# A change to a kernel

A Trainium2 kernel in raw Bass. Each change is traced through the code before it is run; then its result is given, and at the end why.

## The inputs

From the reference program:

~~~python
kernel_name = 'mk_decoder_postln_d2_seqx_r4_f7ab2e'
~~~

The reference program's inputs, by name, type and shape:

~~~text
x: float32 [8, 256, 512]
ctx_2048: float32 [8, 256, 512]
L0_attn_Wq: float32 [512, 512]
L0_attn_Wk: float32 [512, 512]
L0_attn_Wv: float32 [512, 512]
L0_attn_Wo: float32 [512, 512]
L0_xattn_ssm_kernel: float32 [32, 512]
L0_xattn_D: float32 [32]
L0_ffn_weight: float32 [512, 512]
L0_ffn_norm_weight: float32 [512]
L1_attn_Wqkv: float32 [8192, 512]
L1_attn_Wz: float32 [4096, 512]
L1_attn_Wb: float32 [32, 512]
L1_attn_Wa: float32 [32, 512]
L1_attn_conv_w: float32 [8192, 4]
L1_attn_dt_bias: float32 [32]
L1_attn_A_log: float32 [32]
L1_attn_norm_w: float32 [128]
L1_attn_Wout: float32 [512, 4096]
L1_xattn_decay: float32 [1, 16, 1]
L1_ffn_W1: float32 [2048, 512]
L1_ffn_W2: float32 [512, 2048]
~~~

## The kernel

This version passes the check below. Parts that the changes do not touch are left out, as marked.

~~~python
import numpy as np
from contextlib import ExitStack
import concourse.bass as bass
from concourse import mybir
F32 = mybir.dt.float32
F16 = mybir.dt.float16
BF16 = mybir.dt.bfloat16
ALU = mybir.AluOpType
ACT = mybir.ActivationFunctionType
AX = mybir.AxisListType
ENG = mybir.EngineType
P = 128
B, S, D = 8, 256, 512
TOK = B * S
NT = TOK // P
KC = D // P
class Signal:
    def __init__(self, sem, per=0, step=1):
        self.sem, self.per, self.step = sem, per, step
    def at(self, k, unit=0):
        return unit * (self.per * self.step) + k * self.step
# ... lines 22 to 26 left out
class Parts:
# ... lines 28 to 34 left out
    def sb(self, name, shape, dt=F32):
        return self.ctx.enter_context(self.nc.sbuf_tensor(f"{self.stage}_{name}", shape, dt))
    def banks(self):
        return [self.ctx.enter_context(self.nc.psum_tensor(f"{self.stage}_bank{i}", [P, 512], F32))
# ... lines 39 to 46 left out
        self.loaded = {name: pt.counter(name + "_loaded", 0, 16) for name, _, _, _ in loads}
# ... lines 48 to 72 left out
def norm_stage(nc, X, name, guarded=False, square=None, product=None):
    with ExitStack() as ctx:
        pt = Parts(nc, name, ctx)
        sb = pt.sb
        st, mv = sb("st", [P, NT, 6]), sb("mv", [P, NT, 2])
        var, rs, t = sb("var", [P, NT]), sb("rs", [P, NT]), sb("t", [P, NT])
        nb = sb("nb", [P, NT])
        M, iM, ov = sb("M", [P, NT]), sb("iM", [P, NT]), sb("ov", [P, NT])
        mxs, gd, sca = pt.counter("max"), pt.counter("guard"), pt.counter("scaled")
        shift, sact, moved = pt.counter("shift"), pt.counter("scaled_act"), pt.counter("moments_act")
        by_act = NT if product else BY_ACT
        turned, multiplied = pt.counter("turned"), pt.counter("multiplied")
        if product:
            (ahead, ident), bank = product, pt.banks()
            R = ahead.to["R"]
        SA = STATS_BY_ACT
        junk, sm = sb("junk", [P, SA, D]), sb("sums", [P, 3, SA])
# ... lines 90 to 93 left out
        def _(dve):
# ... lines 95 to 141 left out
            if square is not None:
                ve.tensor_tensor(t[:, :], rs[:, :], rs[:, :], ALU.mult).then_inc(newton.sem, 1)
                dve.wait_ge(newton.sem, newton.at(4))
                ve.tensor_tensor(square[:, :], t[:, :], mv[:, :, 1], ALU.mult).then_inc(newton.sem, 1)
            ve.scalar_tensor_tensor(nb[:, :], mv[:, :, 0], -1.0, rs[:, :], ALU.mult, ALU.mult)\
                .then_inc(shift.sem, 1)
# ... lines 148 to 155 left out
        if product:
            @block.tensor
            def _(pe):
                pe.wait_ge(ahead.loaded["R"].sem, ahead.loaded["R"].at(1))
# ... lines 160 to 167 left out
        def _(act):
            nc.scalar.preload_act_table_set("natural_log_exp_and_others")
            if guarded:
                act.wait_ge(gd.sem, gd.at(2))
                for i in range(SA):
                    nc.scalar.activation(X[:, i, :], X[:, i, :], ACT.Copy, scale=iM[:, i:i + 1]).then_inc(sact.sem, 1)
# ... lines 174 to 179 left out
            nc.scalar.activation(sm[:, 1, :], sm[:, 0, :], ACT.Copy, scale=-1.0 / D).then_inc(squares.sem, 1)
            act.wait_ge(squares.sem, squares.at(1))
            for i in range(SA):
                nc.scalar.activation(junk[:, i, :], X[:, i, :], ACT.Square, bias=sm[:, 1, i:i + 1],
                                     accum_out=sm[:, 2, i:i + 1]).then_inc(squares.sem, 1)
            act.wait_ge(ve_.sem, ve_.at(1))
            nc.scalar.activation(t[:, :], var[:, :], ACT.Ln).then_inc(tab.sem, 1)
            act.wait_ge(tab.sem, tab.at(1))
            nc.scalar.activation(rs[:, :], t[:, :], ACT.Exp, scale=-0.5).then_inc(tab.sem, 1)
            act.wait_ge(shift.sem, shift.at(1))
            for i in range(by_act):
                nc.scalar.activation(X[:, i, :], X[:, i, :], ACT.Identity, bias=nb[:, i:i + 1],
                                     scale=rs[:, i:i + 1]).then_inc(out.sem, 1)
# ... lines 193 to 197 left out
def attn_uses():
    ahead = ["q0", "k0", "v0", "v1", "q1", "k1", "q2", "k2", "q3", "k3"]
# ... lines 200 to 208 left out
def attn_stage(nc, X, consts, ahead, x_dram, xT, WqT, WkT, WvT, WoT, ctxT, dec, decayed):
    with ExitStack() as ctx:
        pt = Parts(nc, "attn", ctx)
        sb, counter = pt.sb, pt.counter
# ... lines 213 to 217 left out
        SC = float(HD) ** -0.5
        W = {n: sb("w" + n, [P, KC, D]) for n in "qkv"}
        W["o"] = W["q"]
        Wh, Wl = ({n: sb(f"w{n}{part}", [P, KC, D], F16) for n in "qkvo"} for part in "hl")
        xt = sb("xt", [P, 2, KC, S])
# ... lines 223 to 225 left out
        ib, mneg = sb("ib", [P, P], BF16), sb("mneg", [P, 3, P], BF16)
        mx, nm = sb("mx", [P, 2, 2, 4]), sb("nm", [P, 2, 2, 4])
        rs, ri = sb("rs", [P, 2, 2, 4]), sb("ri", [P, 2, 4])
# ... lines 229 to 240 left out
        st, mv = sb("st", [P, NT, 6]), sb("mv", [P, NT, 2])
        var, rn, tn, nb = (sb(n, [P, NT]) for n in ("var", "rn", "tn", "nb"))
# ... lines 243 to 249 left out
        wo, add = counter("wout"), counter("added")
# ... lines 251 to 261 left out
        def _(sp):
            sp.dma_start(xt[:, 0, :, :], xT[:, :, 0:S]).then_inc(load[0].sem, 16)
            for n, src in zip("qkv", (WqT, WkT, WvT)):
                sp.dma_start(W[n][:, :, :], src).then_inc(wl[n].sem, 16)
            sp.dma_start(xt[:, 1, :, :], xT[:, :, S:2 * S]).then_inc(load[1].sem, 16)
# ... lines 267 to 270 left out
            def x_load(n):
                sp.wait_ge(xls.sem, xls.at(n - 1))
                sp.dma_start(xt[:, n % 2, :, :], xT[:, :, n * S:(n + 1) * S]).then_inc(load[n % 2].sem, 16)
# ... lines 274 to 295 left out
        def _(pool):
            gp = nc.gpsimd
            gp.memset(mneg[:, :, :], 0.0).then_inc(cst.sem, 1)
            gp.tensor_copy(ib[:, :], ident[:, :]).then_inc(cst.sem, 1)
# ... lines 300 to 420 left out
        def _(act):
            se = nc.scalar
            se.preload_act_table_set("natural_log_exp_and_others")
            def weight_high(n):
                act.wait_ge(wl[n].sem, wl[n].at(1))
                se.activation(flat(Wh[n][:, :, :]), flat(W[n][:, :, :]), ACT.Copy, scale=WS).then_inc(wh[n].sem, 1)
            def x_high(n):
# ... lines 428 to 430 left out
                se.activation(flat(x16[:, n % 2, :, :]), flat(xt[:, n % 2, :, :]), ACT.Copy).then_inc(xhs.sem, 1)
            def take(i):
# ... lines 433 to 443 left out
                se.activation(dst, src, ACT.Copy, scale=1.0 / WS).then_inc(pc.sem, 1)
            def exps(j):
# ... lines 446 to 448 left out
                for r in range(4):
                    se.activation(pr[:, j % 2, r, P:3 * P], sc4[:, r, P:3 * P], ACT.Exp, bias=nm[:, j % 2, 1, r:r + 1],
                                  scale=SC, accum_out=rs[:, j % 2, 1, r:r + 1])
                    last = se.activation(pr[:, j % 2, r, 0:P], sc4[:, r, 0:P], ACT.Exp,
                                         bias=nm[:, j % 2, 0, r:r + 1], scale=SC,
                                         accum_out=rs[:, j % 2, 0, r:r + 1])
                last.then_inc(ex.sem, 1)
            def acopy(j):
                act.wait_ge(av.sem, av.at(j + 1))
                se.activation(ah[:, j % KC, :], vb[:, 0:S], ACT.Copy).then_inc(ahs.sem, 1)
            def ctx_square(p):
                act.wait_ge(cload[p % 2].sem, cload[p % 2].at(p // 2 + 1))
                se.activation(ctx2[:, p % 2, :], ctx2[:, p % 2, :], ACT.Square).then_inc(csq.sem, 1)
# ... lines 462 to 467 left out
            def norm_root(n):
                t = slice(2 * n, 2 * n + 2)
                act.wait_ge(vars_.sem, vars_.at(n + 1))
                se.activation(tn[:, t], var[:, t], ACT.Ln).then_inc(ln.sem, 1)
                act.wait_ge(ln.sem, ln.at(n + 1))
                se.activation(rn[:, t], tn[:, t], ACT.Exp, scale=-0.5).then_inc(root.sem, 1)
# ... lines 474 to 508 left out
        def _(dve):
            ve = nc.vector
            def reciprocals(j):
# ... lines 512 to 514 left out
                ve.reciprocal(ri[:, :, :], rs[:, j % 2, :, :]).then_inc(rec.sem, 1)
            def maxima(j):
                dve.wait_ge(sc.sem, sc.at(j + 1))
                ve.tensor_reduce(mx[:, j % 2, 1, :], sc4[:, :, P:3 * P], AX.X, ALU.max).then_inc(mxs.sem, 1)
                ve.tensor_reduce(mx[:, j % 2, 0, :], sc4[:, :, 0:P], AX.X, ALU.max).then_inc(mxs.sem, 1)
                dve.wait_ge(mxs.sem, mxs.at(2 * j + 2))
                ve.tensor_scalar(nm[:, j % 2, :, :], mx[:, j % 2, :, :], -SC, None, ALU.mult).then_inc(nms.sem, 1)
# ... lines 522 to 530 left out
            def x_low(n):
                dve.wait_ge(xhs.sem, xhs.at(n + 1))
                ve.tensor_tensor(flat(xlow[:, n % 2, :, :]), flat(xt[:, n % 2, :, :]), flat(x16[:, n % 2, :, :]),
                                 ALU.subtract).then_inc(xls.sem, 1)
            def alow(j):
                dve.wait_ge(ahs.sem, ahs.at(j + 1))
                ve.tensor_tensor(al[:, j % KC, :], vb[:, 0:S], ah[:, j % KC, :], ALU.subtract).then_inc(als.sem, 1)
# ... lines 538 to 557 left out
            def norm_stats(n):
                for i in (2 * n, 2 * n + 1):
                    dve.wait_ge(add.sem, add.at(i + 1))
                    ve.bn_stats(st[:, i, :], X[:, i, :]).then_inc(stats.sem, 1)
                for i in (2 * n, 2 * n + 1):
                    dve.wait_ge(stats.sem, stats.at(i + 1))
                    ve.bn_aggr(mv[:, i, :], st[:, i, :]).then_inc(mom.sem, 1)
                dve.wait_ge(mom.sem, mom.at(2 * n + 2))
                t = slice(2 * n, 2 * n + 2)
                ve.tensor_scalar(var[:, t], mv[:, t, 1], 1e-5, None, ALU.add).then_inc(vars_.sem, 1)
# ... lines 568 to 610 left out
CH, HR = 32, 8
HW = 12
# ... lines 613 to 616 left out
def conv_stage(nc, X, consts, ahead, kpad, dskip, kp_dram, chunks, ternary, wscales):
    with ExitStack() as ctx:
        pt = Parts(nc, "conv", ctx)
        sb, counter = pt.sb, pt.counter
        bank = pt.banks()
        ident = consts["ident"]
        C = ahead.to["C"]
# ... lines 624 to 635 left out
        kadd, xt, xc = counter("kadd"), counter("xt"), counter("xc")
# ... lines 637 to 639 left out
        wf = sb("wf", [P, 3, D])
        wt = spare[:, 0:D].bitcast(BF16).rearrange("p (a d) -> p a d", a=2)
# ... lines 642 to 662 left out
        def toeplitz(h):
            return bass.AP(kp_dram.tensor, h * PADK, [[1, P], [1, D]])
# ... lines 665 to 700 left out
        def _(pool):
# ... lines 702 to 709 left out
            pool.wait_ge(ahead.loaded["C"].sem, ahead.loaded["C"].at(1))
            pool.wait_ge(zero.sem, zero.at(1))
            pool.wait_ge(xc.sem, xc.at(KC * 4))
# ... lines 713 to 742 left out
        def _(pe):
            te = nc.tensor
            for j in range(KC * 4):
                kc, tg = j // 4, j % 4
                if j >= 4:
                    pe.wait_ge(xc.sem, xc.at(j - 3))
# ... lines 749 to 751 left out
                last.then_inc(xt.sem, 1)
# ... lines 753 to 777 left out
        def _(act):
            for j in range(KC * 4):
                kc, tg = j // 4, j % 4
                act.wait_ge(xt.sem, xt.at(j + 1))
                dst = xT[:, kc, :].rearrange("p (t r) -> p t r", r=HW)[:, tg * 64:(tg + 1) * 64, :]
                src = bank[j % 4][:, :].rearrange("p (t r) -> p t r", r=HR)
                nc.scalar.activation(dst[:, :, 0:HR], src, ACT.Copy)
                nc.scalar.activation(dst[:, :, HR:HW], src[:, :, 0:HW - HR], ACT.Copy).then_inc(xc.sem, 1)
            act.sem_inc(g["yc"].sem, 2 * g["yc"].per)
            def weight_sum(c):
# ... lines 788 to 792 left out
                nc.scalar.activation(wt[:, c % 2, :], wf[:, c % 3, :], ACT.Abs, accum_out=wpart[:, c:c + 1])\
                    .then_inc(wused.sem, 1)
            def weight_totals():
                act.wait_ge(wused.sem, wused.at(NC_))
                for m in range(3):
                    if m:
                        act.wait_ge(wsum.sem, wsum.at(m))
                    nc.scalar.activation(wt[:, 0, 0:len(of[m])], wpart[:, of[m][0]:of[m][-1] + 1], ACT.Identity,
                                         accum_out=wtot[:, 0, m:m + 1]).then_inc(wsum.sem, 1)
            def weight_ternary(c):
# ... lines 803 to 808 left out
                nc.scalar.activation(wf[:, n % 3, :], wf[:, n % 3, :], ACT.Identity, bias=magic[:, 0:1],
                                     scale=wscale[:, 1, m:m + 1]).then_inc(wround.sem, 1)
# ... lines 811 to 813 left out
                nc.scalar.activation(wt[:, c % 2, :], wf[:, n % 3, :], ACT.Sign, bias=magic[:, 1:2])\
                    .then_inc(wused.sem, 1)
            for h in range(CH):
                act.wait_ge(g["mm"].sem, g["mm"].at(1, h + 2))
                act.wait_ge(g["pp"].sem, g["pp"].at(3, h))
                nc.scalar.activation(ys[:, h % 2, :], bank[4 * (h % 2)][:, 0:PAIRS], ACT.Copy)\
# ... lines 820 to 827 left out
        def _(dve):
            ve = nc.vector
            dve.wait_ge(xc.sem, xc.at(KC * 4))
# ... lines 831 to 862 left out
            for m in range(3):
                size = len(of[m]) * P * D
# ... lines 865 to 875 left out
def ffn0_stage(nc, X, consts, ahead, normw, square):
    with ExitStack() as ctx:
        pt = Parts(nc, "ffn0", ctx)
        sb, counter = pt.sb, pt.counter
        bank = pt.banks()
        ident = consts["ident"]
        wq, wscale = ahead.to["W"], ahead.to["scale"]
        gam = sb("gam", [P, D])
        xn = sb("xn", [P, NT, D])
        v, t, r = (sb(n, [P, NT]) for n in ("v", "t", "r"))
        mx = sb("mx", [P, NT])
        sc = sb("sc", [P, 8])
        xq = sb("xq", [P, 4, D], BF16)
        xqT = sb("xqT", [P, 4, KC, P], BF16)
        ib = sb("ib", [P, P], BF16)
        ld = counter("load", 0, 16)
        names = ("v", "tab", "nt", "xn", "xg", "mx", "gm", "sc", "q1", "q2", "tr", "tc", "mm", "add", "ib")
# ... lines 893 to 898 left out
        def _(pool):
            gp = nc.gpsimd
            gp.tensor_copy(ib[:, :], ident[:, :]).then_inc(g["ib"].sem, 1)
            pool.wait_ge(g["mx"].sem, g["mx"].at(NT + 1))
            gp.partition_all_reduce(sc[:, 1:2], sc[:, 0:1], P, bass.bass_isa.ReduceOp.max).then_inc(g["gm"].sem, 1)
        @block.scalar
        def _(act):
            s_ = nc.scalar
            s_.preload_act_table_set("natural_log_exp_and_others")
            act.wait_ge(g["v"].sem, g["v"].at(1))
            s_.activation(t[:, :], v[:, :], ACT.Ln).then_inc(g["tab"].sem, 1)
            act.wait_ge(g["tab"].sem, g["tab"].at(1))
            s_.activation(r[:, :], t[:, :], ACT.Exp, scale=-0.5).then_inc(g["tab"].sem, 1)
            for i in range(NT):
# ... lines 913 to 915 left out
                s_.activation(xqT[:, i % 4, :, :].rearrange("p a b -> p (a b)"),
                              bank[i % 2][:, 0:256].bitcast(BF16), ACT.Copy).then_inc(g["tc"].sem, 1)
        @block.vector
        def _(dve):
# ... lines 920 to 932 left out
            for i in range(NT):
                dve.wait_ge(g["xn"].sem, g["xn"].at(i + 1))
                ve.tensor_reduce(mx[:, i:i + 1], xn[:, i, :], AX.X, ALU.max, apply_absolute_value=True)\
                    .then_inc(g["mx"].sem, 1)
            dve.wait_ge(g["mx"].sem, g["mx"].at(NT))
            ve.tensor_reduce(sc[:, 0:1], mx[:, :], AX.X, ALU.max).then_inc(g["mx"].sem, 1)
# ... lines 939 to 943 left out
            dve.wait_ge(ahead.loaded["scale"].sem, ahead.loaded["scale"].at(1))
# ... lines 945 to 948 left out
            def quantise(i):
# ... lines 950 to 954 left out
                ve.tensor_scalar(xq[:, i % 4, :], xn[:, i, :], MAGIC, 127.0, ALU.subtract, ALU.min).then_inc(g["q2"].sem, 1)
# ... lines 956 to 962 left out
                                            ALU.add).then_inc(g["add"].sem, 1)
        @block.tensor
        def _(pe):
            te = nc.tensor
            pe.wait_ge(g["ib"].sem, g["ib"].at(1))
            for i in range(NT + 1):
                if i < NT:
# ... lines 970 to 972 left out
                    for kc in range(KC):
                        last = te.transpose(bank[i % 2][:, kc * 64:(kc + 1) * 64].bitcast(BF16),
                                            xq[:, i % 4, kc * P:(kc + 1) * P], ib[:, :])
                    last.then_inc(g["tr"].sem, 1)
                j = i - 1
                if j >= 0:
                    pe.wait_ge(g["tc"].sem, g["tc"].at(j + 1))
                    pe.wait_ge(ahead.loaded["W"].sem, ahead.loaded["W"].at(1))
                    if j >= 4:
                        pe.wait_ge(g["add"].sem, g["add"].at(j - 3))
                    for kc in range(KC):
                        last = te.matmul(bank[4 + j % 4][:, :], xqT[:, j % 4, kc, :], wq[:, kc, :], start=(kc == 0),
                                         stop=(kc == KC - 1))
                    last.then_inc(g["mm"].sem, 1)
def ffn1_stage(nc, X, consts, ahead, mv):
    with ExitStack() as ctx:
        pt = Parts(nc, "ffn1", ctx)
        sb, counter = pt.sb, pt.counter
        bank = pt.banks()
        ident = consts["ident"]
        FF = ahead.to["W1"].shape[2]
        FC = FF // P
        NB = FF // 512
        w1q, w2q, wscale = ahead.to["W1"], ahead.to["W2"], ahead.to["scale"]
        ib = sb("ib", [P, P], BF16)
        mx, inv, tok = (sb(n, [P, 2, NT]) for n in ("mx", "inv", "tok"))
# ... lines 999 to 1011 stand in the diff
            gp.tensor_copy(ib[:, :], ident[:, :]).then_inc(g["ib"].sem, 1)
        @block.scalar
        def _(act):
            s_ = nc.scalar
            s_.preload_act_table(ACT.Silu)
            def up(t):
                for n in range(NB):
                    act.wait_ge(g["m1"].sem, g["m1"].at(n + 1, t))
                    if t >= 2 and n == 0:
                        act.wait_ge(g["hq"].sem, g["hq"].at(2, t - 2))
                    s_.activation(h[:, t % 2, n * 512:(n + 1) * 512], bank[n][:, :], ACT.Silu,
                                  scale=tok[:, 0, t:t + 1]).then_inc(g["sl"].sem, 1)
            def xcopy(t):
                act.wait_ge(g["xt"].sem, g["xt"].at(1, t))
                if t >= 2:
                    act.wait_ge(g["m1"].sem, g["m1"].at(4, t - 2))
# ... lines 1028 to 1046 stand in the diff
            def scales(part, t, src, m, sig):
                k = 0
                ve.tensor_scalar(mx[:, part, t:t + 1], mx[:, part, t:t + 1], 1e-5, 1.0 / 127.0, ALU.max, ALU.mult)\
                    .then_inc(sig.sem, 1)
                dve.wait_ge(sig.sem, sig.at(1, t))
                ve.reciprocal(inv[:, part, t:t + 1], mx[:, part, t:t + 1]).then_inc(sig.sem, 1)
                ve.tensor_scalar(tok[:, part, t:t + 1], mx[:, part, t:t + 1], wscale[:, 0, m + 1:m + 2],
                                 None, ALU.mult).then_inc(sig.sem, 1)
                dve.wait_ge(sig.sem, sig.at(3, t))
            def quantise_x(t):
                ve.tensor_reduce(mx[:, 0, t:t + 1], X[:, t, :], AX.X, ALU.max, apply_absolute_value=True)\
                    .then_inc(g["mx"].sem, 1)
                dve.wait_ge(g["mx"].sem, g["mx"].at(1, t))
                scales(0, t, None, 0, g["inv"])
                xx = xf[:, t % 2, :]
                ve.tensor_scalar(xx, X[:, t, :], inv[:, 0, t:t + 1], MAGIC, ALU.mult, ALU.add)\
                    .then_inc(g["x1"].sem, 1)
                dve.wait_ge(g["x1"].sem, g["x1"].at(1, t))
                if t >= 2:
                    dve.wait_ge(g["xt"].sem, g["xt"].at(1, t - 2))
                ve.tensor_scalar(xq[:, t % 2, :], xx, MAGIC, 127.0, ALU.subtract, ALU.min).then_inc(g["x1"].sem, 1)
            def quantise_h(t):
                dve.wait_ge(g["sl"].sem, g["sl"].at(4, t))
                hh = h[:, t % 2, :]
                ve.tensor_reduce(mx[:, 1, t:t + 1], hh, AX.X, ALU.max, apply_absolute_value=True)\
                    .then_inc(g["hx"].sem, 1)
                dve.wait_ge(g["hx"].sem, g["hx"].at(1, t))
                scales(1, t, None, 1, g["hs"])
                ve.tensor_scalar(hh, hh, inv[:, 1, t:t + 1], MAGIC, ALU.mult, ALU.add).then_inc(g["hq"].sem, 1)
                dve.wait_ge(g["hq"].sem, g["hq"].at(1, t))
# ... lines 1077 to 1102 stand in the diff
            pe.wait_ge(g["ib"].sem, g["ib"].at(1))
            def turned_x(t):
                pe.wait_ge(g["x1"].sem, g["x1"].at(2, t))
                if t >= 1:
                    pe.wait_ge(g["xc"].sem, g["xc"].at(1, t - 1))
                for kc in range(KC):
                    last = te.transpose(bank[4][:, kc * 64:(kc + 1) * 64].bitcast(BF16),
                                        xq[:, t % 2, kc * P:(kc + 1) * P], ib[:, :])
                last.then_inc(g["xt"].sem, 1)
            turned_x(0)
            pe.wait_ge(ahead.loaded["W1"].sem, ahead.loaded["W1"].at(1))
            for t in range(NT + 2):
                if t < NT:
                    pe.wait_ge(g["xc"].sem, g["xc"].at(1, t))
                    for n in range(NB):
                        if t >= 1:
                            pe.wait_ge(g["sl"].sem, g["sl"].at(n + 1, t - 1))
                        for kc in range(KC):
                            last = te.matmul(bank[n][:, :], xqT[:, t % 2, kc, :], w1q[:, kc, n * 512:(n + 1) * 512],
                                             start=(kc == 0), stop=(kc == KC - 1))
                        last.then_inc(g["m1"].sem, 1)
# ... lines 1124 to 1152 stand in the diff
CS = 1.0 / (XS * WS)
LEVELS = 7
SLOTS = 14
JOBS = [("w3", -2), ("q", 2), ("k", 2), ("v0", 2), ("z0", 0), ("v1", 2), ("z1", 0),
        ("w0", -1), ("w1", -1), ("w2", -1)]
PIECES = {"z": 24, "w": 6, "q": 12, "k": 12, "v": 12}
AT = {job: i for i, (job, _) in enumerate(JOBS)}
QKV = {"q": 0, "k": 1, "v0": 2, "v1": 3}
OUT = (3, 4)
ROOM = [8, 7, 7, 6, 7, 8, 7, 8, 9, 6, 7, 6, 6, 99]
def fill_plan():
    todo = [(j, m) for j, (job, _) in enumerate(JOBS) for m in range(PIECES[job[0]])]
    plan = []
    for room in ROOM:
        plan.append([])
        while todo and room > 0:
            j, m = todo.pop(0)
            plan[-1].append((j, m))
            room -= 0.5 if JOBS[j][0][0] == "z" else 1.0
# ... lines 1172 to 1175 left out
        self.add = add
# ... lines 1177 to 1187 left out
def delta_stage(nc, X, consts, WbaT, dtb, alog, Wqkv, Wz, Wout, convw, normw, gt_dram):
    with ExitStack() as ctx:
        pt = Parts(nc, "delta", ctx)
        sb, counter = pt.sb, pt.counter
        bank = pt.banks()
# ... lines 1193 to 1199 left out
        oh, ol = sb("oh", [P, 2, D], F16), sb("ol", [P, 2, D], F16)
# ... lines 1201 to 1234 left out
        for name, per in dict(
# ... lines 1236 to 1238 left out
            pa=7, px=5, pd=6, pm=7, xc=5, xt=7, xir=1, xti=1,
# ... lines 1240 to 1359 left out
        def _(pool):
# ... lines 1361 to 1402 left out
            def turn(it):
# ... lines 1404 to 1431 left out
                def squares_low(i):
                    after("sq", i + 1, 2)
                    gp.tensor_tensor(sql[:, i, :], sq[:, i, :], high_half(i), ALU.subtract).then_inc(g["sql"].sem, 1)
                def products_low(i):
                    after("fh", i + 1, 2)
                    gp.tensor_tensor(Fl[:, :, 1 - i, :], by_half(i), Fh[:, :, 1 - i, :], ALU.subtract)\
# ... lines 1438 to 1471 left out
                def split_low(n):
# ... lines 1473 to 1478 left out
                    gp.tensor_tensor(split_to(n, it.u(1), 1), LA[:, :, split_from[n]:split_from[n] + P],
                                     split_to(n, it.u(1), 0), ALU.subtract).then_inc(g["alo"].sem, 1)
# ... lines 1481 to 1489 left out
                def low_L(c):
# ... lines 1491 to 1493 left out
                    gp.tensor_tensor(Ll16[:, :, :].rearrange("p (q c) i -> p q c i", c=2)[:, :, c, :],
                                     LA[:, :, L00 - P * c:L00 - P * c + P],
                                     Lt16[:, par, :, :].rearrange("p (q c) i -> p q c i", c=2)[:, :, c, :],
                                     ALU.subtract).then_inc(g["ll"].sem, 1)
# ... lines 1498 to 1510 left out
        def _(act):
            sc = nc.scalar
            sc.preload_act_table_set("natural_log_exp_and_others")
            for j in range(KC * 4):
                kc, tg = j // 4, j % 4
                act.wait_ge(pro["t"].sem, pro["t"].at(j + 1))
                sc.activation(xh[:, kc, tg * 512:(tg + 1) * 512], bank[j % 4][:, :], ACT.Copy, scale=XS)\
# ... lines 1518 to 1520 left out
            def high(name, c, kh):
                act.wait_ge(w_load[name].sem, w_load[name].at(1, kh))
                sc.activation(chunk(name, c, 1), chunk(name, c, 0), ACT.Copy, scale=split_scale(name))\
                    .then_inc(w_hi[name].sem, 1)
            def conv_weights(kh):
                act.wait_ge(w_load["c"].sem, w_load["c"].at(1, kh))
                sc.activation(cw[:, :], st_c[:, :], ACT.Copy, scale=CS).then_inc(w_c.sem, 1)
# ... lines 1528 to 1531 left out
            for n in range(2):
                act.wait_ge(pro["ws"].sem, pro["ws"].at(4 + 3 * n))
                sc.activation(ex, ab, ACT.Exp, scale=-1.0).then_inc(pro["sp"].sem, 1)
                act.wait_ge(pro["sp"].sem, pro["sp"].at(2 + 2 * n))
                sc.activation(lnn, ex, ACT.Ln, bias=1.0).then_inc(pro["sp"].sem, 1)
# ... lines 1537 to 1544 left out
            def turn(it):
# ... lines 1546 to 1548 left out
                def decays(b_, off):
# ... lines 1550 to 1553 left out
                    for v_ in range(2):
                        q = 2 * b_ + v_
                        sc.activation(EL[:, q, 0:256], EL[:, q, 0:256], ACT.Exp,
                                      bias=cju[:, 2 * b_, v_:v_ + 1]).then_inc(g["e"].sem, 1)
                        sc.activation(EL[:, q, 256:384], EL[:, q, 256:384], ACT.Exp,
                                      bias=cju[:, 2 * b_ + 1, v_:v_ + 1]).then_inc(g["e"].sem, 1)
                def output_squares(c, off):
# ... lines 1561 to 1566 left out
                    for q in range(4):
                        m = 2 * q + c
                        sc.activation(og[:, m, :], bank[OUT[c]][:, q * P:(q + 1) * P], ACT.Square,
                                      accum_out=so[:, m:m + 1]).then_inc(g["so"].sem, 1)
                def output_norm():
# ... lines 1572 to 1576 left out
                    sc.activation(rn[:, :], lr[:, :], ACT.Exp, scale=-0.5).then_inc(g["rn0"].sem, 1)
                def output_scaled(b_):
# ... lines 1579 to 1582 left out
                    for c in range(2):
                        for q in (2 * b_, 2 * b_ + 1):
                            m = 2 * q + c
                            sc.activation(og[:, m, :], bank[OUT[c]][:, q * P:(q + 1) * P], ACT.Copy,
                                          scale=rn[:, m:m + 1]).then_inc(g["ogs"].sem, 1)
# ... lines 1588 to 1594 left out
                def level_x(lvl, off):
# ... lines 1596 to 1598 left out
                    sc.activation(left(Xi[:, :, :], lvl), comp(bank[5], lvl), ACT.Copy).then_inc(g["xc"].sem, 1)
                def first_answer(k):
# ... lines 1601 to 1604 left out
                    sc.activation(flat(W16[:, k, :, :]), src[:, :], ACT.Copy).then_inc(g["u0"].sem, 1)
                def products_high(i):
# ... lines 1607 to 1610 left out
                    sc.activation(Fh[:, :, 1 - i, :], by_half(i), ACT.Copy).then_inc(g["fh"].sem, 1)
# ... lines 1612 to 1621 left out
                def token_major(b_):
# ... lines 1623 to 1629 left out
                    for c in range(2):
                        last = sc.activation(v4[:, :, c, :], src[:, :, c, :], ACT.Copy,
                                             scale=sk[:, 2 * b_ + c:2 * b_ + c + 1])
# ... lines 1633 to 1652 left out
                def silu_job(job):
# ... lines 1654 to 1658 left out
                    if i < 2:
# ... lines 1660 to 1662 left out
                        sc.activation(sq[:, i, :], F[:, i, :], ACT.Square).then_inc(g["sq"].sem, 1)
# ... lines 1664 to 1670 left out
                def key_norm():
# ... lines 1672 to 1676 left out
                    sc.activation(sk[:, :], lk[:, :], ACT.Exp, scale=0.5).then_inc(g["sk"].sem, 1)
# ... lines 1678 to 1744 left out
        def _(dve):
# ... lines 1746 to 1759 left out
            def low(name, c, kh):
                dve.wait_ge(w_hi[name].sem, w_hi[name].at(c + 1, kh))
                ve.scalar_tensor_tensor(chunk(name, c, 2), chunk(name, c, 0), split_scale(name), chunk(name, c, 1),
                                        ALU.mult, ALU.subtract).then_inc(w_lo[name].sem, 1)
# ... lines 1764 to 1796 left out
            def turn(it):
# ... lines 1798 to 1822 left out
                def level_xt(lvl, off):
                    if not it.has(off):
                        return
                    if lvl == 0:
# ... lines 1827 to 1830 left out
                        ve.tensor_tensor(half(XT[:, par, :, :]), half(Lt16[:, par, :, :]), bc(first[:, :], 1, 8),
                                         ALU.mult).then_inc(g["xt"].sem, 1)
                        return
                    after("pd", lvl, off)
                    ve.tensor_copy(right(XT[:, it.u(off) % 2, :, :], lvl), comp(bank[7], lvl))\
                        .then_inc(g["xt"].sem, 1)
# ... lines 1837 to 1894 left out
                def second_chunk():
# ... lines 1896 to 1899 left out
                    ve.tensor_tensor(t16[:, :, :], v2, heads(bank[2]), ALU.subtract).then_inc(g["t16"].sem, 1)
                    ve.tensor_tensor(v2, v2, heads(bank[2]), ALU.subtract).then_inc(g["t2"].sem, 1)
# ... lines 1902 to 1987 left out
        def _(pe):
# ... lines 1989 to 2025 left out
            def turn(it):
# ... lines 2027 to 2045 left out
                def piece(j, m):
# ... lines 2047 to 2061 left out
                    if kind == "z":
                        sub, r = m // 12, m % 12
                        kc, part = r // 3, r % 3
                        tok = (4 * u + 2 * int(job[1]) + sub) * P
                        xx, ww = ((xh, zh), (xl, zh), (xh, zl))[part]
                        ins = te.matmul(bk[:, sub * 256:(sub + 1) * 256], xx[:, kc, tok:tok + P], ww[:, kc, :],
# ... lines 2068 to 2076 left out
                    else:
                        kc, part = m // 3, m % 3
                        tok = u * 512
                        ww, xx = ((qkvh, xh), (qkvh, xl), (qkvl, xh))[part]
                        ins = te.matmul(bk[:, :], ww[:, QKV[job], kc, :], xx[:, kc, tok:tok + 512],
# ... lines 2082 to 2088 left out
                def level_a(lvl, off):
# ... lines 2090 to 2098 left out
                    else:
                        after("xc", lvl - 1, off)
# ... lines 2101 to 2106 left out
                def level_b(lvl, off):
                    if not it.has(off):
                        return
                    xt = XT[:, it.u(off) % 2, :, :]
                    after("pm", lvl + 1, off)
                    after("xt", lvl, off)
# ... lines 2113 to 2115 left out
                    rhs = lambda m: right(xt, lvl)[:, m, :, :]
                    if lvl < LEVELS - 1:
                        for m in range(8):
                            last = te.matmul(comp(bank[5], lvl)[:, m, :, :], xt[:, m, :],
# ... lines 2120 to 2192 left out
                def answer(c, k):
                    if not it.has(0):
                        return
                    if k == 0 and c == 0:
                        after("v16", 1, 0)
                        after("xt", 7, 0)
# ... lines 2199 to 2298 left out
                fill(13)
            turns(turn)
HALVES = (range(0, 7), range(7, NT))
def last_norm_stage(nc, X, mv, out):
    with ExitStack() as ctx:
        pt = Parts(nc, "last", ctx)
        var, rs, t, nb = (pt.sb(n, [P, NT]) for n in ("var", "rs", "t", "nb"))
        variance, tab, newton, shift = (pt.counter(n) for n in ("var", "tab", "newton", "shift"))
        by_act, by_dve = (pt.counter(n) for n in ("by_act", "by_dve"))
        stored = pt.counter("stored", 0, 16)
        block = ctx.enter_context(nc.Block())
        @block.sync
        def _(sp):
            for n in range(len(HALVES[1])):
                for tiles, done in zip(HALVES, (by_act, by_dve)):
                    if n < len(tiles):
                        sp.wait_ge(done.sem, done.at(n + 1))
                        sp.dma_start(out[:, tiles[n], :], X[:, tiles[n], :]).then_inc(stored.sem, 16)
            sp.wait_ge(stored.sem, stored.at(NT))
# ... lines 2318 to 2324 stand in the diff
            ve.scalar_tensor_tensor(t[:, :], t[:, :], -0.5, var[:, :], ALU.mult, ALU.mult).then_inc(newton.sem, 1)
# ... lines 2326 to 2335 stand in the diff
            nc.scalar.preload_act_table_set("natural_log_exp_and_others")
            act.wait_ge(variance.sem, variance.at(1))
            nc.scalar.activation(t[:, :], var[:, :], ACT.Ln).then_inc(tab.sem, 1)
            act.wait_ge(tab.sem, tab.at(1))
            nc.scalar.activation(rs[:, :], t[:, :], ACT.Exp, scale=-0.5).then_inc(tab.sem, 1)
            act.wait_ge(shift.sem, shift.at(1))
            for i in HALVES[0]:
                nc.scalar.activation(X[:, i, :], X[:, i, :], ACT.Identity, bias=nb[:, i:i + 1],
                                     scale=rs[:, i:i + 1]).then_inc(by_act.sem, 1)
def weight_chunks(a):
    ff = a["W1"].shape[2]
    return [(0, a["W0"][:, k, :]) for k in range(KC)] \
        + [(1, a["W1"][:, k, n * D:(n + 1) * D]) for k in range(KC) for n in range(ff // D)] \
        + [(2, a["W2"][:, k, :]) for k in range(ff // P)]
def decoder(nc, a, out):
    filters = nc.dram_tensor("filters", (CH, PADK), F32, kind="Internal").ap()
    g_rows = nc.dram_tensor("g_rows", (NVH, TOK), F32, kind="Internal").ap()
    decayed = nc.dram_tensor("decayed", (P, KC, TOK), F32, kind="Internal").ap()
    ternary = nc.dram_tensor("ternary", (P, len(weight_chunks(a)), D), BF16, kind="Internal").ap()
    wscales = nc.dram_tensor("wscales", (P, 2, 3), F32, kind="Internal").ap()
    with ExitStack() as ctx:
        X = ctx.enter_context(nc.sbuf_tensor("X", [P, NT, D], F32))
        consts = make_consts(nc, ctx)
        with ExitStack() as nxt:
            ahead = Ahead(nc, "conv", nxt, [("C", [P, KC, B * CH * HW], a["ctx_rev"], F32)], begun=False)
            attn_stage(nc, X, consts, ahead, a["x"].rearrange("b (h p) d -> p (b h) d", p=P), a["xT"], a["WqT"],
                       a["WkT"], a["WvT"], a["WoT"], a["ctxT"], a["decay"], decayed)
            conv_stage(nc, X, consts, ahead, a["filters"], a["dskip"], filters, weight_chunks(a),
                       ternary, wscales)
        with ExitStack() as nxt:
            ahead = Ahead(nc, "ffn0", nxt, [("W", [P, KC, D], ternary[:, 0:KC, :], BF16),
                                            ("scale", [P, 2, 3], wscales, F32)])
            square = nxt.enter_context(nc.sbuf_tensor("square", [P, NT], F32))
            norm_stage(nc, X, "norm1", square=square)
            ffn0_stage(nc, X, consts, ahead, a["gamma"], square)
# ... lines 2371 to 2373 left out
        with ExitStack() as nxt:
            ahead = Ahead(nc, "decay", nxt, [("R", [P, KC, TOK], decayed, F32)])
            norm_stage(nc, X, "norm3", product=(ahead, consts["ident"]))
        with ExitStack() as nxt:
            ff = a["W1"].shape[2]
            up, down = ternary[:, KC:KC + KC * ff // D, :], ternary[:, KC + KC * ff // D:, :]
            ahead = Ahead(nc, "ffn1", nxt, [("W1", [P, KC, ff], up.rearrange("p (k n) d -> p k (n d)", k=KC), BF16),
                                            ("W2", [P, ff // P, D], down, BF16),
                                            ("scale", [P, 2, 3], wscales, F32)])
            moments = nxt.enter_context(nc.sbuf_tensor("moments", [P, NT, 2], F32))
            norm_stage(nc, X, "norm4", guarded=True)
            ffn1_stage(nc, X, consts, ahead, moments)
            last_norm_stage(nc, X, moments, out.rearrange("b (h p) d -> p (b h) d", p=P))
def layouts(i):
# ... lines 2388 to 2399 left out
    out = {
# ... lines 2401 to 2413 left out
        "Wout": i["L1_attn_Wout"].reshape(D, NKH, 2, DK).transpose(1, 3, 2, 0).reshape(NKH, DK, 2 * D),
        "conv_w": by_key_head(i["L1_attn_conv_w"]).transpose(0, 2, 1, 3).reshape(NKH, DK, 16),
        "norm_w": i["L1_attn_norm_w"].reshape(DK, 1),
        "decay": _np.repeat(i["L1_xattn_decay"].reshape(-1), D // 16).reshape(KC, P).T,
        "W1": weights(i["L1_ffn_W1"]), "W2": weights(i["L1_ffn_W2"]),
    }
    return {k: _np.ascontiguousarray(v) for k, v in out.items()}
def kernel(**inputs):
# ... lines 2422 to 2428 left out
    out = nc.dram_tensor("out_0", (B, S, D), F32, kind="ExternalOutput").ap()
# ... lines 2430 to 2432 left out
~~~

## The check

Each version is built for the chip and then run in the instruction-level simulator with its race detector on. The run must end, and the outputs must be finite and agree with the reference within bounds. A version can fail by a data race, a semaphore race, a deadlock, NaN or inf, wrong values, a read of memory that it has not written, or a refusal by the build. The simulator fills memory that was never written with NaN and refuses most reads of bytes that still belong to an earlier tile.

## Change 1, to the kernel above

~~~diff
--- before.py
+++ after.py
@@ -999,13 +999,15 @@
         xf, xq = sb("xf", [P, 2, D]), sb("xq", [P, 2, D], BF16)
         xqT = sb("xqT", [P, 2, KC, P], BF16)
         h = sb("h", [P, 2, FF])
-        st = sb("st", [P, 2, 6])
+        total, junk = sb("total", [P, NT]), sb("junk", [P, 2, D])
         hq = sb("hq", [P, 2, FF], BF16)
         hqT = sb("hqT", [P, 2, FC, P], BF16)
         g = {n: counter(n, c) for n, c in dict(
-            ib=1, mx=1, inv=3, x1=2, xt=1, xc=1, m1=4, sl=4, st=1, mo=1,
+            ib=1, mx=1, inv=3, x1=2, xt=1, xc=1, m1=4, sl=4, st=3,
             hx=1, hs=3, hq=2, ht=4, hc=4, m2=1, add=1).items()}
         block = ctx.enter_context(nc.Block())
+        def turned_h(n):
+            return bank[5 + n % 2][:, 0:256]
         @block.gpsimd
         def _(pool):
             gp = nc.gpsimd
@@ -1028,19 +1030,32 @@
                 s_.activation(xqT[:, t % 2, :, :].rearrange("p a b -> p (a b)"),
                               bank[4][:, 0:256].bitcast(BF16), ACT.Copy).then_inc(g["xc"].sem, 1)
             xcopy(0)
-            for t in range(NT + 1):
+            def moments(t):
+                act.wait_ge(g["add"].sem, g["add"].at(1, t))
+                if t >= 1:
+                    act.wait_ge(g["st"].sem, g["st"].at(3, t - 1))
+                s_.activation(junk[:, 0, :], X[:, t, :], ACT.Identity, accum_out=total[:, t:t + 1])\
+                    .then_inc(g["st"].sem, 1)
+                act.wait_ge(g["st"].sem, g["st"].at(1, t))
+                s_.activation(mv[:, t, 0:1], total[:, t:t + 1], ACT.Copy, scale=-1.0 / D).then_inc(g["st"].sem, 1)
+                act.wait_ge(g["st"].sem, g["st"].at(2, t))
+                s_.activation(junk[:, 1, :], X[:, t, :], ACT.Square, bias=mv[:, t, 0:1], accum_out=mv[:, t, 1:2])\
+                    .then_inc(g["st"].sem, 1)
+            for t in range(NT + 4):
                 if t < NT:
                     up(t)
                 if t + 1 < NT:
                     xcopy(t + 1)
                 j = t - 1
-                if j >= 0:
+                if 0 <= j < NT:
                     for n in range(4):
                         act.wait_ge(g["ht"].sem, g["ht"].at(n + 1, j))
                         if j >= 2 and n == 0:
                             act.wait_ge(g["m2"].sem, g["m2"].at(1, j - 2))
                         s_.activation(hqT[:, j % 2, 4 * n:4 * n + 4, :].rearrange("p a b -> p (a b)"),
-                                      bank[5 + n % 2][:, 0:256].bitcast(BF16), ACT.Copy).then_inc(g["hc"].sem, 1)
+                                      turned_h(n).bitcast(BF16), ACT.Copy).then_inc(g["hc"].sem, 1)
+                if t >= 4:
+                    moments(t - 4)
         @block.vector
         def _(dve):
             ve = nc.vector
@@ -1077,26 +1092,18 @@
                 if t >= 2:
                     dve.wait_ge(g["ht"].sem, g["ht"].at(4, t - 2))
                 ve.tensor_scalar(hq[:, t % 2, :], hh, MAGIC, 127.0, ALU.subtract, ALU.min).then_inc(g["hq"].sem, 1)
-            def moments(t):
-                dve.wait_ge(g["add"].sem, g["add"].at(1, t))
-                ve.bn_stats(st[:, t % 2, :], X[:, t, :]).then_inc(g["st"].sem, 1)
-                dve.wait_ge(g["st"].sem, g["st"].at(1, t))
-                ve.bn_aggr(mv[:, t, :], st[:, t % 2, :]).then_inc(g["mo"].sem, 1)
             dve.wait_ge(ahead.loaded["scale"].sem, ahead.loaded["scale"].at(1))
             quantise_x(0)
-            for t in range(NT + 2):
+            for t in range(NT + 3):
                 if t + 1 < NT:
                     quantise_x(t + 1)
-                if 0 <= t - 1 < NT:
-                    quantise_h(t - 1)
-                j = t - 2
-                if j >= 1:
-                    moments(j - 1)
+                j = t - 3
                 if j >= 0:
                     dve.wait_ge(g["m2"].sem, g["m2"].at(1, j))
                     ve.scalar_tensor_tensor(X[:, j, :], bank[7][:, :], tok[:, 1, j:j + 1], X[:, j, :], ALU.mult,
                                             ALU.add).then_inc(g["add"].sem, 1)
-            moments(NT - 1)
+                if 0 <= t - 1 < NT:
+                    quantise_h(t - 1)
         @block.tensor
         def _(pe):
             te = nc.tensor
@@ -1124,29 +1131,31 @@
                 if t + 1 < NT:
                     turned_x(t + 1)
                 j = t - 1
-                if 0 <= j < NT:
-                    pe.wait_ge(g["hq"].sem, g["hq"].at(2, j))
-                    for n in range(4):
+                k = t - 2
+                for n in range(4):
+                    if 0 <= j < NT:
+                        if n == 0:
+                            pe.wait_ge(g["hq"].sem, g["hq"].at(2, j))
                         if n >= 2:
                             pe.wait_ge(g["hc"].sem, g["hc"].at(n - 1, j))
                         elif j >= 1:
                             pe.wait_ge(g["hc"].sem, g["hc"].at(n + 3, j - 1))
                         for i in range(4):
                             c = 4 * n + i
-                            last = te.transpose(bank[5 + n % 2][:, i * 64:(i + 1) * 64].bitcast(BF16),
+                            last = te.transpose(turned_h(n)[:, i * 64:(i + 1) * 64].bitcast(BF16),
                                                 hq[:, j % 2, c * P:(c + 1) * P], ib[:, :])
                         last.then_inc(g["ht"].sem, 1)
-                if 0 <= j < NT:
-                    if j >= 1:
-                        pe.wait_ge(g["add"].sem, g["add"].at(1, j - 1))
-                    else:
-                        pe.wait_ge(ahead.loaded["W2"].sem, ahead.loaded["W2"].at(1))
-                    for c in range(FC):
-                        if c % 4 == 0:
-                            pe.wait_ge(g["hc"].sem, g["hc"].at(c // 4 + 1, j))
-                        last = te.matmul(bank[7][:, :], hqT[:, j % 2, c, :], w2q[:, c, :], start=(c == 0),
-                                         stop=(c == FC - 1))
-                    last.then_inc(g["m2"].sem, 1)
+                    if 0 <= k < NT:
+                        if n == 0 and k >= 1:
+                            pe.wait_ge(g["add"].sem, g["add"].at(1, k - 1))
+                        if n == 0 and k == 0:
+                            pe.wait_ge(ahead.loaded["W2"].sem, ahead.loaded["W2"].at(1))
+                        pe.wait_ge(g["hc"].sem, g["hc"].at(n + 1, k))
+                        for c in range(4 * n, 4 * n + 4):
+                            last = te.matmul(bank[7][:, :], hqT[:, k % 2, c, :], w2q[:, c, :], start=(c == 0),
+                                             stop=(c == FC - 1))
+                        if n == 3:
+                            last.then_inc(g["m2"].sem, 1)
 NKH, NVH, DK = 16, 32, 128
 NU = NKH * 4
 XS, WS = 16.0, 256.0
@@ -2318,7 +2327,7 @@
         @block.vector
         def _(dve):
             ve = nc.vector
-            ve.tensor_scalar(var[:, :], mv[:, :, 1], 1e-5, None, ALU.add).then_inc(variance.sem, 1)
+            ve.tensor_scalar(var[:, :], mv[:, :, 1], 1.0 / D, 1e-5, ALU.mult, ALU.add).then_inc(variance.sem, 1)
             dve.wait_ge(tab.sem, tab.at(2))
             ve.tensor_tensor(t[:, :], rs[:, :], rs[:, :], ALU.mult).then_inc(newton.sem, 1)
             dve.wait_ge(newton.sem, newton.at(1))
@@ -2326,10 +2335,9 @@
             dve.wait_ge(newton.sem, newton.at(2))
             ve.scalar_tensor_tensor(rs[:, :], t[:, :], 1.5, rs[:, :], ALU.add, ALU.mult).then_inc(newton.sem, 1)
             dve.wait_ge(newton.sem, newton.at(3))
-            ve.scalar_tensor_tensor(nb[:, :], mv[:, :, 0], -1.0, rs[:, :], ALU.mult, ALU.mult)\
-                .then_inc(shift.sem, 1)
+            ve.tensor_tensor(nb[:, :], mv[:, :, 0], rs[:, :], ALU.mult).then_inc(shift.sem, 1)
             for i in HALVES[1]:
-                ve.tensor_scalar(X[:, i, :], X[:, i, :], mv[:, i, 0:1], rs[:, i:i + 1], ALU.subtract, ALU.mult)\
+                ve.tensor_scalar(X[:, i, :], X[:, i, :], mv[:, i, 0:1], rs[:, i:i + 1], ALU.add, ALU.mult)\
                     .then_inc(by_dve.sem, 1)
         @block.scalar
         def _(act):
~~~

### Trace

1. The diff, hunk by hunk.
- Allocation: `st` is replaced by `total` [P, 16] and `junk` [P, 2, 512]; counter `st` goes from 1 to 3 per unit, `mo` is dropped; `turned_h(n)` names `bank[5 + n % 2][:, 0:256]`.
- ScalarE: new `moments(t)` with three activations; the loop runs to `NT + 4`, calling `moments(t - 4)` last.
- VectorE: `moments` removed; the loop runs to `NT + 3`; the add into `X[:, j, :]` lags by 3 and precedes `quantise_h(t - 1)`.
- TensorE: the `bank[7]` matmuls lag to `k = t - 2` and interleave with the h transposes.
- `last_norm_stage`: `var`, `nb` and the VectorE half use the new meaning of `mv`.

2. Trip counts, NT = 16. The TensorE loop is `range(NT + 2)`, t = 0..17, so k reaches 15 at t = 17. VectorE t = 0..18 gives j = 15 at t = 18. ScalarE t = 0..19 gives `moments(15)` at t = 19, and `0 <= j < NT` stops the copies at 15. FF: `m1=4` gives NB = 4, FF = 2048, FC = 16, so `range(4 * n, 4 * n + 4)` covers c = 0..15, with `start` at c = 0 and `stop` at c = 15. All tiles are covered.

3. Can the waits form a cycle? Order per trip t:
- PE: needs xc(t), sl(t-1), makes m1(t); needs x1(t+1), makes xt(t+1); needs hq(t-1); per n needs hc, makes ht(t-1, n); needs add(t-3), hc(t-2); makes m2(t-2).
- ACT: up(t) needs m1(t), hq(t-2); xcopy(t+1) needs xt(t+1), m1(t-1); copies need ht(t-1), m2(t-3); moments needs add(t-4).
- DVE: quantise_x(t+1) needs xt(t-1); add(t-3) needs m2(t-3); quantise_h(t-1) needs sl(t-1), ht(t-3).

DVE trip t needs xt(t-1) from PE trip t-2, m2(t-3) from PE trip t-1, sl(t-1) from ACT trip t-1, ht(t-3) from PE trip t-2: all earlier trips. PE trip t needs x1(t+1), hq(t-1) and add(t-3), all from DVE trip t, which needs nothing of PE trip t. ACT trip t needs hq(t-2) and add(t-4) from DVE trip t-1, m2(t-3) from PE trip t-1. Inside trip t, ht(j, n) for n ≥ 2 waits `hc.at(n - 1, j)`, the copy of group n-2, which waits only on ht group n-2. `hc.at(n + 1, k)` comes from ACT trip t-1. Trip 5 by numbers: PE waits add ≥ 3 (tile 2), made at DVE t = 5 after m2 ≥ 3, made at PE t = 4. Last trip: PE t = 17 waits add ≥ 15 (tile 14), DVE t = 17 waits m2 ≥ 15, from PE t = 16. The graph points backwards only.

4. `bank[7]`. Is the group for tile k started while VectorE still reads tile k-1? `pe.wait_ge(g["add"].sem, g["add"].at(1, k - 1))` at n = 0 stands before the `start` matmul. The reader waits `m2.at(1, j)`, raised by the c = 15 matmul; the Trainium skill, "PSUM — Partial Sum Buffer", states that matmuls start and complete in program order. Do interleaved transposes disturb the open group? The same page says a 2-byte transpose clears written-bits of its own bank. Transposes write banks 4, 5, 6; m1 writes banks 0..3. Bank 7 keeps its bits through all 16 matmuls.

5. Banks 5 and 6. `turned_h(n)[:, i * 64:(i + 1) * 64]` addresses the same columns as before, up to 256. Group 0 of tile j overwrites bank 5 after `hc.at(3, j - 1)`, the copy of group 2; group 1 after `hc.at(4, j - 1)`; groups 2 and 3 after `hc.at(1, j)` and `hc.at(2, j)`. Each is the last reader of that bank.

6. Two-slot SBUF buffers.
- `hqT[:, j % 2]`: ACT writes tile j in trip j+1, PE reads it in trip j+2. The previous reader, tile j-2, finishes with m2(j-2), and `act.wait_ge(g["m2"].sem, g["m2"].at(1, j - 2))` covers it. While PE trip t reads slot (t-2) % 2, ACT writes slot (t-1) % 2.
- `hq`: the write waits `ht.at(4, t - 2)`; `h`: `up` waits `hq.at(2, t - 2)`.
- `tok[:, 1, j]` is one column per tile, written in `scales` at DVE trip j+1 ahead of the wait on `sig.at(3, t)`, read at trip j+3.
The longer lag overruns none of them.

7. `moments(t)` by hand. t = 0: wait add ≥ 1; Identity writes `junk[:, 0]` and `total[:, 0]`, st = 1; wait st ≥ 1; Copy writes `mv[:, 0, 0]` = −total/512, st = 2; wait st ≥ 2; Square with that bias accumulates into `mv[:, 0, 1]`, st = 3. t = 1 waits `st.at(3, 0)` = 3, then 4 and 5. t = 15 waits 45, 46, 47 and ends at 48. Are the repeated writes of `junk` ordered? The wait on `st.at(3, t - 1)` precedes both. Each increment is waited on before the next is issued, so every wait has one possible source. `total` and both `mv` columns are written before their first read; `junk` is never read. After add(t), nothing in the stage writes `X[:, t, :]`, so the ACT reads are safe.

8. Removed block. The old `moments` took with it the waits `add.at(1, t)` and `st.at(1, t)` on VectorE. These guarded `bn_stats` and `bn_aggr` only. The new neighbours of the add, `quantise_x(t+1)` and `quantise_h(t-1)`, touch `X[:, t+1]`, `h` and other columns of `tok`; add(j) reads X[j], last read by `quantise_x(j)`, a read that the wait on `x1.at(1, t)` covers. `mo` has no printed waiter.

9. Legality and tables. Operands are fp32 SBUF tiles with [P, 1] pointer bias and `accum_out`. Copy takes an immediate scale and no bias. `preload_act_table(ACT.Silu)` is active; the Trainium skill, "ScalarE: Activation LUTs", says copy and identity sit in every set and that the back end places a load before any activation that needs one, which covers Square. `junk` adds 4096 bytes per partition, `total` 64; W1, W2, X and h sum to 16 + 16 + 32 + 16 KiB, far from the limit.

10. Arithmetic. `mv[:, :, 0]` = −mean, `mv[:, :, 1]` = Σ(x − mean)². `var` = sum/512 + 1e-5. `nb` = (−mean)·rs, so ACT computes x·rs − mean·rs. VectorE computes (x + (−mean))·rs with `ALU.add`. Both signs are flipped consistently, and the Newton lines use `var`, not `mv`.

11. Stage boundary. `mv` is now written by ScalarE and read first by VectorE in `last_norm_stage` without a printed semaphore. Each stage opens its own `nc.Block()`; the code that orders blocks is not printed. The last three writes carry `then_inc` on `st`, as engine-attached completions. No printed line shows a fault here, and it stays the open risk.

12. Weighing. No cycle, bank conflict, unwritten read or sign error follows from the printed lines. The riskiest new access inside the stage is the restart of `bank[7]` against the VectorE add, closed by `pe.wait_ge(g["add"].sem, g["add"].at(1, k - 1))`; next is the `hqT` reuse, closed by the `m2.at(1, j - 2)` wait. The residual risk is step 11. The version should pass.

Verdict before the run: it passes the check (chance of passing: 85 in 100).

### Result

The version passed the check.

## Why change 1 passed

A near version failed with a data race:

~~~text
PsumBankConflict: PSUM bank conflict (core 0): Activation READ(ffn1_bank5) and the earlier PE WRITE(ffn1_bank5) both use PSUM bank 5, partitions 0-31, and nothing orders them: the earlier instruction is PE instruction #27983 and engine Activation is only synchronized with PE instructions through #27979.
Prior Instruction I-59658 :  PE Matmult out=[dt.bfloat16@ffn1_bank5_set+896:[[1024, 128], [1, 128]]] in=[dt.bfloat16@ffn1_ib_set:[[128, 128], [1, 128]], dt.bfloat16@ffn1_hq_set+896:[[4096, 128], [1, 128]]] start_tensor_calc=True stop_tensor_calc=True is_transpose=True tile_size=(128, 128) tile_position=(0, 0)  update:S[ffn1_ht]++1
[cut]
~~~

From that version to this one:

~~~diff
--- before.py
+++ after.py
@@ -1008,7 +1008,5 @@
         block = ctx.enter_context(nc.Block())
         def turned_h(n):
-            return bank[5][:, (n % 2) * 256:(n % 2 + 1) * 256]
-        def down(j):
-            return bank[6 + j % 2][:, :]
+            return bank[5 + n % 2][:, 0:256]
         @block.gpsimd
         def _(pool):
@@ -1100,11 +1098,11 @@
                 if t + 1 < NT:
                     quantise_x(t + 1)
-                if 0 <= t - 1 < NT:
-                    quantise_h(t - 1)
                 j = t - 3
                 if j >= 0:
                     dve.wait_ge(g["m2"].sem, g["m2"].at(1, j))
-                    ve.scalar_tensor_tensor(X[:, j, :], down(j), tok[:, 1, j:j + 1], X[:, j, :], ALU.mult,
+                    ve.scalar_tensor_tensor(X[:, j, :], bank[7][:, :], tok[:, 1, j:j + 1], X[:, j, :], ALU.mult,
                                             ALU.add).then_inc(g["add"].sem, 1)
+                if 0 <= t - 1 < NT:
+                    quantise_h(t - 1)
         @block.tensor
         def _(pe):
@@ -1149,11 +1147,11 @@
                         last.then_inc(g["ht"].sem, 1)
                     if 0 <= k < NT:
-                        if n == 0 and k >= 2:
-                            pe.wait_ge(g["add"].sem, g["add"].at(1, k - 2))
+                        if n == 0 and k >= 1:
+                            pe.wait_ge(g["add"].sem, g["add"].at(1, k - 1))
                         if n == 0 and k == 0:
                             pe.wait_ge(ahead.loaded["W2"].sem, ahead.loaded["W2"].at(1))
                         pe.wait_ge(g["hc"].sem, g["hc"].at(n + 1, k))
                         for c in range(4 * n, 4 * n + 4):
-                            last = te.matmul(down(k), hqT[:, k % 2, c, :], w2q[:, c, :], start=(c == 0),
+                            last = te.matmul(bank[7][:, :], hqT[:, k % 2, c, :], w2q[:, c, :], start=(c == 0),
                                              stop=(c == FC - 1))
                         if n == 3:
~~~

The tightest place is the hand-off of the h transposes from TensorE to ScalarE. `return bank[5 + n % 2][:, 0:256]` keeps it right. TensorE issues group n+1 without waiting for the copy of group n, so neighbouring groups need different banks. A bank is reused only behind `hc.at(n - 1, j)` or `hc.at(n + 3, j - 1)`, the copy of two groups earlier.

The near version returned `bank[5][:, (n % 2) * 256:(n % 2 + 1) * 256]`, putting both groups in halves of one bank. The message's write at `ffn1_bank5_set+896` is fp32 column 448 = 256 + 3 × 64. Its input `ffn1_hq_set+896` is chunk c = 7 of slot 0, the last transpose of group 1. ScalarE was synchronised only through #27979, four PE instructions before #27983. The read is likely the group 0 copy of tile 0, guarded only by `ht.at(1, j)`.

The rule comes from the message and from the Trainium skill, "PSUM — Partial Sum Buffer": two engines on one bank and quadrant collide even at disjoint columns, with an error status and wrong data. The same `hc` waits suffice in the passing version because the groups alternate between banks 5 and 6. Neither version was run on a chip.

The trace in hindsight. The forecast was right. Step 5 decided it, by matching each `hc` wait to the last reader of bank 5 or 6, though it never stated the bank-level collision rule. Step 12 ranked the `bank[7]` restart first, while the near version's run points at banks 5 and 6.

Step 3 is false in one word: it says the copy of group n-2 waits only on its `ht` group, but for j ≥ 2 the group 0 copy also waits on `m2.at(1, j - 2)`. That count comes from the previous TensorE trip, so the finding of no cycle stands. 

Step 11 rested on left-out lines, the ordering between blocks. Step 2 inferred FF = 2048 from `m1=4`. Step 9 relied on a table load for Square that no printed line shows. No step asked whether `accum_out` overwrites the unwritten `total` and `mv[:, t, 1:2]`. The pass settles the ordering between blocks, FF and the `accum_out` question for the simulator only; on a chip they are not run.

To carry over. When a change reassigns PSUM regions or re-times a TensorE-to-ScalarE hand-off, map each region to its bank. Check that a group written while the previous one is still being copied out lies in another bank, since disjoint columns of one bank and quadrant still collide.
